# A change to a kernel

A Trainium2 kernel in raw Bass. Each change is traced through the code before it is run; then its result is given, and at the end why.

## The inputs

From the reference program:

~~~python
kernel_name = 'mk_lm_tower_d1_tok_ids256_r4_2d59cb'
~~~

The reference program's inputs, by name, type and shape:

~~~text
x: int32 [8, 1024]
L0_tok_turns: float32 [50257, 4]
L0_tok_poly_coeffs: float32 [4, 5, 64]
L0_attn_Wq: float32 [64, 512]
L0_attn_bq: float32 [512]
L0_attn_Wk: float32 [64, 512]
L0_attn_bk: float32 [512]
L0_attn_Wv: float32 [64, 512]
L0_attn_bv: float32 [512]
L0_attn_Wo: float32 [512, 64]
L0_attn_bo: float32 [64]
L0_ffn_ln1_w: float32 [64]
L0_ffn_ln2_w: float32 [64]
L0_ffn_wq: float32 [64, 64]
L0_ffn_wk: float32 [32, 64]
L0_ffn_wv: float32 [32, 64]
L0_ffn_wo: float32 [64, 64]
L0_ffn_router_w: float32 [8, 64]
L0_ffn_w1: float32 [8, 170, 64]
L0_ffn_w2: float32 [8, 64, 170]
L0_ffn_w3: float32 [8, 170, 64]
~~~

## The kernel

This version passes the check below. Parts that the changes do not touch are left out, as marked.

~~~python
import math
from contextlib import ExitStack
import concourse.bass as bass
from concourse import mybir
ALU = mybir.AluOpType
ACT = mybir.ActivationFunctionType
AX = mybir.AxisListType.X
F32 = mybir.dt.float32
BF16 = mybir.dt.bfloat16
I32 = mybir.dt.int32
P = 128
B, S, D = 8, 1024, 64
NT = B * S // P
TB = S // P
VOCAB, TURNS, DEGS = 50257, 4, 5
H = 8
NHEADS = B * H
# ... lines 18 to 21 left out
QSCALE = 1618.0 / (8.0 * 3.0)
EXPSCALE = 3.0 / (1618.0 * PHI * PHI)
TURN = C1 / (2.0 * math.pi)
EPS = 1e-5
def wait(eng, s, v):
    if not isinstance(v, int) or v > 0:
        eng.wait_ge(s, v)
# ... lines 29 to 32 left out
def embed(nc, ident, hres, xT_dram, wvo, ids, turns, coeffs, Wv, bv, Wo, bo):
    with ExitStack() as ctx:
        def sb(name, shape, dt=F32):
            return ctx.enter_context(nc.sbuf_tensor(name, shape, dt))
        def sem(name):
            return ctx.enter_context(nc.semaphore(name))
# ... lines 39 to 41 left out
        base = sb("base", [P, NT, TURNS])
        mag = sb("mag", [P, NT, TURNS])
        sgn = sb("sgn", [P, NT, TURNS])
        rnd = sb("rnd", [P, NT, TURNS])
        over = sb("over", [P, NT, TURNS])
# ... lines 47 to 62 left out
        xT = sb("xT", [D, 2, S])
        ps_a = ctx.enter_context(nc.psum_tensor("ps_a", [P, 2, 512], F32))
        ps_e = ctx.enter_context(nc.psum_tensor("ps_e", [P, 2, 512], F32))
        ps_x = ctx.enter_context(nc.psum_tensor("ps_x", [P, 2, 1024], F32))
# ... lines 67 to 77 left out
        def _(sp):
            sp.dma_start(ids_i[:], ids.rearrange("b (t p) -> (b t) p", p=P)).then_inc(ids_in, 16)
            sp.dma_start(wv1[0:D, :], Wv).then_inc(w_in, 16)
            sp.dma_start(wv1[D:D + 1, :], bv.rearrange("(a n) -> a n", a=1)).then_inc(w_in, 16)
            sp.dma_start(wo_h[:], Wo.rearrange("(h d) o -> d h o", d=D)).then_inc(w_in, 16)
            sp.dma_start(bo_all[:], bo.partition_broadcast(P)).then_inc(w_in, 16)
            sp.wait_ge(zeroed, 2)
            for j in range(4):
                sp.dma_start(coef4[32 * j:32 * j + TURNS * DEGS, j * D:(j + 1) * D],
                             coeffs.rearrange("t d o -> (t d) o")).then_inc(coef_in, 16)
            for b in range(B):
                sp.wait_ge(nT_sb, b + 1)
                sp.dma_start(xT_dram[:, b * S:(b + 1) * S], xT[:, b % 2, :]).then_inc(nT_out[b % 2], 16)
            for n in nT_out:
                sp.wait_ge(n, 16 * B // 2)
        @block.gpsimd
        def _(pool):
# ... lines 95 to 97 left out
            for t in range(NT):
                nc.gpsimd.indirect_dma_start(
                    out=base[:, t, :], out_offset=None, in_=turns[:, :],
                    in_offset=bass.IndirectOffsetOnAxis(ap=idx[:, t:t + 1], axis=0)).then_inc(got, 16)
        @block.scalar
        def _(act):
# ... lines 104 to 106 left out
            for g in range(NT // 4):
# ... lines 108 to 110 left out
                nc.scalar.activation(pwT[:, g % 2, :], ps_a[:, g % 2, 0:P], ACT.Copy).then_inc(pT_sb, 1)
            act.wait_ge(wT, 1)
            nc.scalar.activation(wvT[:, 0:4, :], ps_x[0:D, 0, 0:4 * (D + 1)].rearrange("p (h c) -> p h c", h=4),
                                 ACT.Copy).then_inc(wT_sb, 1)
            nc.scalar.activation(wvT[:, 4:8, :], ps_x[0:D, 1, 0:4 * (D + 1)].rearrange("p (h c) -> p h c", h=4),
                                 ACT.Copy).then_inc(wT_sb, 1)
            act.wait_ge(wm, 1)
            nc.scalar.activation(wvo[:], ps_a[0:D + 1, 0, :], ACT.Copy).then_inc(wm_sb, 1)
# ... lines 119 to 122 left out
            for b in range(B):
# ... lines 124 to 126 left out
                nc.scalar.activation(xT[:, b % 2, :], ps_x[0:D, b % 2, :], ACT.Copy).then_inc(nT_sb, 1)
        @block.vector
        def _(dve):
# ... lines 130 to 141 left out
            pv = pw[:, :, 0:TURNS * DEGS].rearrange("p n (t d) -> p n t d", d=DEGS)
# ... lines 143 to 176 left out
        def _(pe):
# ... lines 178 to 180 left out
            for h in range(H):
                mm = nc.tensor.transpose(ps_x[0:D, h // 4, (h % 4) * (D + 1):(h % 4 + 1) * (D + 1)],
                                         wv1[:, h * D:(h + 1) * D], ident[0:D + 1, 0:D + 1])
            mm.then_inc(wT, 1)
# ... lines 185 to 196 left out
                nc.tensor.matmul(ps_e[:, (g // 2) % 2, o:o + 4 * D], pwT[:, g % 2, :], coef4[:],
                                 start=True, stop=True).then_inc(emb, 1)
            pe.wait_ge(wT_sb, 2)
            for h in range(H):
                mm = nc.tensor.matmul(ps_a[0:D + 1, 0, h * D:(h + 1) * D], wvT[:, h, :], wo_h[:, h, :],
                                      start=True, stop=True)
            mm.then_inc(wm, 1)
            for b in range(B):
                pe.wait_ge(normed, b + 1)
                if b >= 2:
                    pe.wait_ge(nT_sb, b - 1)
                for t in range(TB):
                    mm = nc.tensor.transpose(ps_x[0:D, b % 2, t * P:(t + 1) * P], xn[:, b % 2, t, :], ident[:])
                mm.then_inc(nT, 1)
def lattice(nc, ident, hres, xT_dram, wvo, Wq, bq, Wk, bk):
    RING = 4
    with ExitStack() as ctx:
        def sb(name, shape, dt=F32):
            return ctx.enter_context(nc.sbuf_tensor(name, shape, dt))
# ... lines 216 to 224 stand in the diff
        mag = sb("mag2", [P, 4, 512])
        near = sb("near", [P, 4, 512], I32)
        att = sb("att", [P, 2, TB, S])
        nturn = sb("nturn", [P, TB, S], BF16)
        ag = sb("ag", [P, TB, S])
        work = sb("work", [P, RING, S])
        sinb = sb("sinb", [P, RING, S])
        mx = sb("mx", [P, 2, 2 * TB])
        nb = sb("nb", [P, 2, TB])
        ssum = sb("ssum", [P, TB])
        rs = sb("rs", [P, TB])
        negI = sb("negI", [P, P], BF16)
        halfpi = sb("halfpi", [P, 1])
        banks = ctx.enter_context(nc.psum_tensor("banks", [P, 7, 512], F32))
        outp = ctx.enter_context(nc.psum_tensor("outp", [P, 512], F32))
        names = ("consts loadq loadv projd qk_sb vald v_sb qk mags rounded kept factor filtered bias expd "
                 "recip weights weights2 turned xpose squared gauss agd cosd acd nned sined tmul av evac folded "
                 "outd").split()
        (consts, loadq, loadv, projd, qk_sb, vald, v_sb, qk, mags, rounded, kept, factor, filtered, bias,
         expd, recip, weights, weights2, turned, xpose, squared, gauss, agd, cosd, acd, nned, sined, tmul,
         av, evac, folded, outd) = (sem("l_" + n) for n in names)
# ... lines 246 to 263 stand in the diff
            iteration(0, 0)
            iteration(1, 1)
            with eng.Fori(1, NHEADS // 2 - 1) as i:
                iteration(2 * i, 0)
                iteration(2 * i + 1, 1)
            for t in range(NHEADS - 2, NHEADS + 2):
                iteration(t, t % 2)
        def stages(t, par, s):
            for stage in (2, 1, 0):
                g = t - stage
                if not isinstance(g, int) or 0 <= g < NHEADS:
                    yield g, (par - stage) % 2, s + STEPS * stage
        def folds(g, p):
            if isinstance(g, int):
                return g // 2
            return (g - p) // 2
        def score_bank(n):
            return banks[:, n % 3]
        def turn_pair(k):
            return banks[:, 3 + k % 2 * 2:5 + k % 2 * 2]
        def pair(t):
            return t.rearrange("p (c n) -> p c n", n=512)
        @block.sync
        def _(sp):
            def tokens(t):
# ... lines 289 to 308 stand in the diff
            load_q(2)
            load_v(0)
            with sp.Fori(3, NHEADS) as t:
                load_q(t)
                load_v(t - 2)
            load_v(NHEADS - 2)
            load_v(NHEADS - 1)
        @block.gpsimd
        def _(pool):
            nc.gpsimd.memset(x[D:D + 1, :], 1.0).then_inc(consts, 1)
            pool.wait_ge(consts, 1)
            nc.gpsimd.memset(negI[:], 0.0).then_inc(consts, 1)
            pool.wait_ge(consts, 2)
            nc.gpsimd.affine_select(out=negI[:], in_=negI[:], compare_op=ALU.not_equal, fill=-1.0,
                                    base=0, pattern=[[-1, P]], channel_multiplier=1).then_inc(consts, 1)
# ... lines 324 to 333 stand in the diff
                        if a - P3 in SINE:
                            k = SINE.index(a - P3)
                            wait(pool, sined, TB * g + k + 1)
                            wait(pool, agd, TB * (g + 1))
                            nc.gpsimd.tensor_tensor(sinb[:, k % RING], sinb[:, k % RING], ag[:, k],
                                                    ALU.mult).then_inc(tmul, 1)
                        if a - NORM in EXP and EXP.index(a - NORM) not in DVE_ROWS:
                            j = EXP.index(a - NORM)
                            held(pool, recip, TB * g + j + 1)
                            nc.gpsimd.tensor_scalar(att[:, p, j], att[:, p, j], rs[:, j:j + 1], TURN,
                                                    ALU.mult, ALU.mult).then_inc(weights, 1)
                        if a - FACT in SCORE:
                            n = SCORE.index(a - FACT)
                            held(pool, kept, NTILE * g + n + 1)
                            nc.gpsimd.tensor_scalar(mag[:, n % 4], mag[:, n % 4], 1.0, PHI,
                                                    ALU.mult, ALU.add).then_inc(factor, 1)
                        if a - RND in SCORE:
                            n = SCORE.index(a - RND)
                            held(pool, mags, NTILE * g + n + 1)
                            held(pool, kept, NTILE * g + n - 3)
                            nc.gpsimd.tensor_scalar(near[:, n % 4], mag[:, n % 4], 1.0 / 6.0, 1.0,
                                                    ALU.add, ALU.mult).then_inc(rounded, 1)
# ... lines 356 to 375 stand in the diff
                        if a == VAL + EV:
                            wait(act, vald, g + 1)
                            wait(act, av, TB * g)
                            nc.scalar.activation(vo[:], outp[:].rearrange("p (t d) -> p t d", d=D),
                                                 ACT.Copy, scale=1.0 / TURN).then_inc(v_sb, 1)
                        if a in EXP:
                            j = EXP.index(a)
                            wait(act, bias, TB * g + j + 1)
                            nc.scalar.activation(att[:, p, j], att[:, p, j], ACT.Exp,
                                                 bias=nb[:, p, j:j + 1], scale=EXPSCALE,
                                                 accum_out=ssum[:, j:j + 1]).then_inc(expd, 1)
                        if a - COS in SINE:
                            k = SINE.index(a - COS)
                            wait(act, xpose, NX * g + TB + k + 1)
                            if k < RING:
                                wait(act, agd, TB * (g + 1) - RING + k + 1)
                            else:
                                wait(act, av, TB * g + k - RING + 1)
                            nc.scalar.activation(pair(work[:, k % RING]), turn_pair(k), ACT.Sin,
                                                 bias=halfpi[:, 0:1], scale=-C2 / TURN).then_inc(cosd, 1)
                        if a - SIN in SINE:
                            k = SINE.index(a - SIN)
                            wait(act, nned, TB * g + k + 1)
                            wait(act, av, TB * g + k - RING + 1)
# ... lines 400 to 407 stand in the diff
                            else:
                                wait(act, agd, TB * g + d - RING + 1)
                            nc.scalar.activation(pair(work[:, d % RING]), turn_pair(d), ACT.Square,
                                                 scale=1.0 / TURN).then_inc(squared, 1)
                    for g, p, a in stages(t, par, s):
                        if a - ABS in SCORE:
                            n = SCORE.index(a - ABS)
                            wait(act, qk, NTILE * g + n + 1)
# ... lines 416 to 423 stand in the diff
            over_heads(act, iteration)
        @block.vector
        def _(dve):
            def iteration(t, par):
                for s in range(STEPS):
                    for g, p, a in stages(t, par, s):
                        if a - MUL in SINE:
                            k = SINE.index(a - MUL)
                            wait(dve, cosd, TB * g + k + 1)
                            nc.vector.tensor_tensor(pair(work[:, k % RING]), turn_pair(k), pair(work[:, k % RING]),
                                                    ALU.mult).then_inc(acd, 1)
                        if a in OUT:
                            half = OUT.index(a)
                            wait(dve, av, TB * g + HALF * (half + 1))
                            if p == 0:
                                nc.vector.tensor_copy(acc[:, half], outp[:]).then_inc(evac, 1)
                            else:
                                nc.vector.tensor_tensor(acc[:, half], outp[:], acc[:, half], ALU.add).then_inc(evac, 1)
                        if a == ADD and p == 1:
                            wait(dve, folded, folds(g, p) + 1)
                            hv = hres[:, bass.ds((g // H) * TB, TB), :]
                            nc.vector.tensor_tensor(hv, outp[:].rearrange("p (t d) -> p t d", d=D), hv,
                                                    ALU.add).then_inc(outd, 1)
                        if a - NORM in EXP:
                            j = EXP.index(a - NORM)
# ... lines 449 to 456 stand in the diff
                                                    ALU.mult).then_inc(agd, 1)
                        if a - NORM in EXP and EXP.index(a - NORM) in DVE_ROWS:
                            j = EXP.index(a - NORM)
                            wait(dve, recip, TB * g + j + 1)
                            nc.vector.tensor_scalar(att[:, p, j], att[:, p, j], rs[:, j:j + 1], TURN,
                                                    ALU.mult, ALU.mult).then_inc(weights2, 1)
                        if a - TURNS in EXP:
                            j = EXP.index(a - TURNS)
                            if j in DVE_ROWS:
                                wait(dve, weights2, 2 * g + j // 4 + 1)
                            else:
                                wait(dve, weights, (TB - 2) * g + j + 1 - j // 4)
                            wait(dve, nned, TB * g)
                            nc.vector.tensor_scalar(nturn[:, j], att[:, p, j], ROUND, -ROUND,
                                                    ALU.add, ALU.add).then_inc(turned, 1)
                    for g, p, a in stages(t, par, s):
                        if a - KEEP in SCORE:
                            n = SCORE.index(a - KEEP)
                            wait(dve, rounded, NTILE * g + n + 1)
                            nc.vector.scalar_tensor_tensor(mag[:, n % 4], near[:, n % 4], 1.0, mag[:, n % 4],
                                                           ALU.mult, ALU.is_gt).then_inc(kept, 1)
                        if a - FILT in SCORE:
                            n = SCORE.index(a - FILT)
                            u, cols = n // 2, slice(n % 2 * 512, (n % 2 + 1) * 512)
                            wait(dve, factor, NTILE * g + n + 1)
                            wait(dve, filtered, NTILE * g + n)
                            wait(dve, xpose, NX * (g - 1))
                            dve.nop(nofuse=True)
                            nc.vector.tensor_tensor_reduce(
                                att[:, p, u, cols], mag[:, n % 4], score_bank(n), 1.0,
                                mx[:, p, n - 1:n] if n % 2 else -3.0e38, ALU.mult, ALU.max,
                                mx[:, p, n:n + 1]).then_inc(filtered, 1)
                        if a - BIAS in SCORE and SCORE.index(a - BIAS) % 2 == 1:
                            n = SCORE.index(a - BIAS)
                            u = n // 2
                            wait(dve, filtered, NTILE * g + n + 1)
                            nc.vector.tensor_scalar(nb[:, p, u:u + 1], mx[:, p, n:n + 1], -EXPSCALE, None,
                                                    ALU.mult).then_inc(bias, 1)
# ... lines 495 to 511 stand in the diff
                wait(pe, weights2, 2 * g + half + 1)
                for c in range(2):
                    kt = 2 * k % TB + c
                    for i in range(4):
                        mm = nc.tensor.matmul(turn_pair(k)[:, c, i * P:(i + 1) * P],
                                              att[:, p, 4 * half + i, kt * P:(kt + 1) * P], ident[:],
                                              is_transpose=True, start=(i == 0), stop=(i == 3), skip_group_check=True)
                mm.then_inc(xpose, 1)
            def iteration(t, par):
                for s in range(STEPS):
                    for g, p, a in stages(t, par, s):
                        if a - RED in SINE:
                            k = SINE.index(a - RED)
                            half = k // HALF
                            wait(pe, acd, TB * g + k + 1)
                            wait(pe, turned, TB * g + 4 * half + 4)
                            for c in range(2):
                                kt = 2 * k % TB + c
                                for i in range(4):
                                    mm = nc.tensor.matmul(turn_pair(k)[:, c, i * P:(i + 1) * P],
                                                          nturn[:, 4 * half + i, kt * P:(kt + 1) * P], negI[:],
                                                          start=False, stop=True, skip_group_check=True)
                            mm.then_inc(nned, 1)
                    for g, p, a in stages(t, par, s):
                        if a in GAUSS:
                            d = GAUSS.index(a)
                            if d < 2:
                                wait(pe, sined, TB * (g - 1) + 7 + d)
                            else:
                                wait(pe, agd, TB * g + d - 1)
                            fill(g, p, d)
                        if a in SINE:
                            k = SINE.index(a)
                            if k < 2:
                                wait(pe, agd, TB * g + 7 + k)
# ... lines 547 to 560 stand in the diff
                            half = k // HALF
                            wait(pe, acd, TB * g + k + 1)
                            wait(pe, tmul, TB * g + k + 1)
                            if k == 0:
                                wait(pe, v_sb, g + 1)
                            if k == HALF:
                                wait(pe, evac, 2 * g + 1)
                            for c in range(2):
                                kt = 2 * k % TB + c
                                for term, rows in ((work, slice(0, D)), (sinb, slice(D, P))):
                                    mm = nc.tensor.matmul(outp[rows], vo[:, kt, :],
                                                          term[:, k % RING, c * 512:(c + 1) * 512],
                                                          start=(kt == 0), stop=(kt == TB - 1), skip_group_check=True)
                            mm.then_inc(av, 1)
                        if a == FOLD and p == 1:
                            wait(pe, evac, 2 * g + 2)
                            for j in range(TB):
                                mm = nc.tensor.matmul(outp[:, j * D:(j + 1) * D],
                                                      acc[:, j // 4, j % 4 * P:(j % 4 + 1) * P], stack[:],
                                                      start=True, stop=True)
                            mm.then_inc(folded, 1)
# ... lines 582 to 595 stand in the diff
NH, NKV, HD = 4, 2, 16
NE, HID = 8, 170
NC = -(-NE * HID // P)
PAIRS = [(e, j) for e in range(NE) for j in range(HID * e // P, (HID * (e + 1) - 1) // P + 1)]
LAG = 2
EPS_RMS = 1e-6
def causal(nc, ident, hres, x2, wqk4, wvT, woT, ln1, cosT, sinT):
    with ExitStack() as ctx:
        def sb(name, shape, dt=F32):
            return ctx.enter_context(nc.sbuf_tensor(name, shape, dt))
        UNITS = [(qt, h) for qt in range(TB) for h in range(NH)]
        NU = len(UNITS)
        sq = sb("c_sq", [P, NT, D])
        s1, mean, s2, var, std, rstd = (sb("c_" + n, [P, NT]) for n in ("s1", "mean", "s2", "var", "std", "rstd"))
        ms, rms, rinv = (sb("c_" + n, [P, NT]) for n in ("ms", "rms", "rinv"))
        lnw = sb("lnw1", [D, 1])
        wqk = sb("c_wqk", [D, 4, P])
        wv = sb("c_wv", [D, NKV * HD])
        wo = sb("c_wo", [D, D])
        cs = sb("c_cs", [P, S])
        sn = sb("c_sn", [P, S])
# ... lines 617 to 619 left out
        xsT = sb("c_xsT", [D, S])
        q_r = sb("c_q", [P, S])
        q_h = sb("c_qh", [P, 2, NH, S])
        k_r = sb("c_k", [P, 2, S])
        own = sb("c_own", [P, NH])
        q_s = sb("c_qs", [P, S])
        k_s = sb("c_ks", [P, S])
        v = sb("c_v", [P, 2, TB * NKV * HD])
        pr = sb("c_pr", [P, 4, S])
        prT = sb("c_prT", [P, 4, S])
# ... lines 630 to 633 left out
        yT = sb("c_yT", [D, S])
        sc = ctx.enter_context(nc.psum_tensor("c_sc", [P, 2, S], F32))
        pt = ctx.enter_context(nc.psum_tensor("c_pt", [P, 3, 512], F32))
        yp = ctx.enter_context(nc.psum_tensor("c_yp", [P, 512], F32))
        names = ("w_in consts wmul ln sqd rooted scaled xT xT_sb proj cosd sind roped pt_done pt_sb sc_done vd v_sb "
                 "maxed expd yd summed spread recip ynorm wo_add").split()
        (w_in, consts, wmul, ln, sqd, rooted, scaled, xT, xT_sb, proj, cosd, sind, roped, pt_done, pt_sb, sc_done,
# ... lines 641 to 644 left out
        PIECES = {9: "x", 13: "p0", 15: "p1", 17: "p2", 19: "p3", 21: "v"}
        SEQUENCE = [x for n in range(NU) for x in [n] + ([PIECES[n]] if n in PIECES else [])]
        SLOT = {kind: i % 2 for i, kind in enumerate(PIECES.values())}
        assert all(SEQUENCE.index(kind) % 2 == s for kind, s in SLOT.items()) and len(SEQUENCE) % 2 == 0
        def score_slot(n):
            return SEQUENCE.index(n) % 2
        def parts(n):
            return UNITS[n][0] // 4 + 1
        def uses(first, last):
            o = []
            for n in range(NU if not last else APPLY_AT + 5):
                m = n - TURN_AT
                if (m >= 0 and not last) or (m < 0 and not first):
# ... lines 658 to 668 left out
        def use(b, what):
            if isinstance(b, int):
                return FIRST.index(what) + 1 if b == 0 else NR * b - SHORT + (LAST if b == B else RING).index(what) + 1
            return NR * b - SHORT + RING.index(what) + 1
        def bank(b, what):
            k = use(b, what) if isinstance(b, int) else RING.index(what) + 1 - SHORT
# ... lines 675 to 696 left out
        def _(sp):
            for dst, src in ((wqk[:], wqk4), (wv[:], wvT), (wo[:], woT), (cs[:], cosT), (sn[:], sinT),
                             (lnw[:], ln1.rearrange("(p a) -> p a", a=1))):
                sp.dma_start(dst, src).then_inc(w_in, 16)
            sp.wait_ge(w_in, 96)
        @block.gpsimd
        def _(pool):
            for tile, fill, n in ((mask, -1e30, 0), (one, 1.0, 2)):
                nc.gpsimd.memset(tile[:], 0.0).then_inc(consts, 1)
                pool.wait_ge(consts, n + 1)
                nc.gpsimd.affine_select(out=tile[:], in_=tile[:],
                                        compare_op=ALU.is_ge if tile is mask else ALU.not_equal, fill=fill,
                                        base=0, pattern=[[-1, P]], channel_multiplier=1).then_inc(consts, 1)
            nc.gpsimd.memset(own[:], 1.0).then_inc(consts, 1)
            for n, (base, sign) in enumerate(((0, 1), (31, -1))):
                pool.wait_ge(consts, 5 + n)
                nc.gpsimd.affine_select(out=own[:], in_=own[:], compare_op=ALU.is_ge, fill=0.0, base=base,
                                        pattern=[[-32 * sign, NH]], channel_multiplier=sign).then_inc(consts, 1)
            pool.wait_ge(consts, 7)
# ... lines 716 to 725 left out
            def body(b, par):
                if exists(b - 1):
                    held(pool, pt_sb, use(b, ("w",)))
                    xv = x2[:, bass.ds((b - 1) * TB, TB), :]
                    hv = hres[:, bass.ds((b - 1) * TB, TB), :]
# ... lines 731 to 735 left out
        def _(act):
# ... lines 737 to 744 left out
            def tokens_out(b):
# ... lines 746 to 748 left out
                nc.scalar.activation(xsT[:], sc[0:D, SLOT["x"]], ACT.Copy).then_inc(xT_sb, 1)
            def values_out(b, par):
                wait(act, vd, b + 1)
                nc.scalar.activation(v[:, par], sc[:, SLOT["v"], 0:TB * NKV * HD], ACT.Copy).then_inc(v_sb, 1)
            tokens_out(0)
            values_out(0, 0)
            def body(b, par):
                for n in range(steps(b)):
                    if exists(b):
# ... lines 758 to 761 left out
                        nc.scalar.activation(pr[:, n % 4, 0:w], sc[:, score_slot(n), 0:w], ACT.Exp,
                                             bias=nm[:, par, n:n + 1], scale=1.0,
# ... lines 764 to 770 left out
        def _(dve):
            dve.wait_ge(w_in, 96)
            nc.vector.tensor_scalar(wqk[:, 0:2], wqk[:, 0:2], lnw[:, 0:1], 1.0 / math.sqrt(HD),
                                    ALU.mult, ALU.mult).then_inc(wmul, 1)
            nc.vector.tensor_scalar(wqk[:, 2:4], wqk[:, 2:4], lnw[:, 0:1], None, ALU.mult).then_inc(wmul, 1)
# ... lines 776 to 798 left out
            def scale_tokens(b):
                wait(dve, xT, b)
                nc.vector.tensor_tensor(xs[:], x2[:, bass.ds(b * TB, TB), :],
                                        rinv[:, bass.ds(b * TB, TB)].unsqueeze(2).to_broadcast([P, TB, D]),
# ... lines 803 to 812 left out
            def body(b, par):
                for n in range(steps(b)):
# ... lines 815 to 845 left out
                    if n == WO_AT and exists(b - 1):
                        wait(dve, pt_done, use(b, ("w",)))
                        xv = x2[:, bass.ds((b - 1) * TB, TB), :]
# ... lines 849 to 852 left out
        def _(pe):
            pe.wait_ge(wmul, 3)
            pe.wait_ge(consts, 7)
# ... lines 856 to 862 left out
            def piece(b, kind):
                if kind == "x":
                    wait(pe, scaled, b + 1)
                    pe.nop(nofuse=True)
                    for t in range(TB):
                        mm = nc.tensor.transpose(sc[0:D, SLOT["x"], t * P:(t + 1) * P], xs[:, t, :], ident[:])
                    mm.then_inc(xT, 1)
                elif kind == "v":
                    for t in range(TB):
                        mm = nc.tensor.matmul(sc[:, SLOT["v"], t * NKV * HD:(t + 1) * NKV * HD],
                                              xsT[:, t * P:(t + 1) * P], wv[:], start=True, stop=True)
                    mm.then_inc(vd, 1)
                else:
# ... lines 876 to 878 left out
                    for c in range(2):
                        mm = nc.tensor.matmul(sc[:, SLOT[kind], c * 512:(c + 1) * 512], wqk[:, int(kind[1])],
                                              xsT[:, c * 512:(c + 1) * 512], start=True, stop=True)
                    mm.then_inc(proj, 1)
            PREPARE = list(PIECES.values())
            for u, kind in enumerate(PREPARE):
# ... lines 885 to 887 left out
            def body(b, par):
                last = {score_slot(n): (b - 1, n) for n in (NU - 2, NU - 1)}
                if isinstance(b, int) and b == 0:
                    last = {SLOT[kind]: (0, kind) for kind in ("p3", "v")}
                for n in range(steps(b)):
                    if exists(b):
# ... lines 894 to 896 left out
                        freed(*last[score_slot(n)])
# ... lines 898 to 906 left out
                        last[score_slot(n)] = (b, n)
                    if n in PIECES and pieces(b):
                        freed(*last[SLOT[PIECES[n]]])
                        pe.nop(nofuse=True)
                        piece(b + 1, PIECES[n])
                        last[SLOT[PIECES[n]]] = (b + 1, PIECES[n])
                    tb, tn = at(b, n, TURN_AT)
                    if exists(tb):
                        wait(pe, expd, NU * tb + tn + 1)
                        for g in range(parts(tn)):
# ... lines 917 to 919 left out
                            for i in range(min(UNITS[tn][0] + 1 - 4 * g, 4)):
                                mm = nc.tensor.transpose(bank(*what)[:, i * P:(i + 1) * P],
                                                         pr[:, tn % 4, (4 * g + i) * P:(4 * g + i + 1) * P], ident[:])
                            mm.then_inc(pt_done, 1)
                    if n == YT_AT and exists(b - 1):
                        for i in range(2):
# ... lines 926 to 928 left out
                            for t in range(4):
                                mm = nc.tensor.transpose(bank(b, ("y", i))[0:D, t * P:(t + 1) * P],
                                                         y[:, 4 * i + t, :], ident[:])
                            mm.then_inc(pt_done, 1)
                    if n == WO_AT and exists(b - 1):
                        wait(pe, pt_sb, use(b, ("y", 1)))
                        pe.nop(nofuse=True)
                        for t in range(TB):
                            mm = nc.tensor.matmul(bank(b, ("w",))[:, t * D:(t + 1) * D], yT[:, t * P:(t + 1) * P],
                                                  wo[:], start=True, stop=True)
                        mm.then_inc(pt_done, 1)
                    ab, an = at(b, n, APPLY_AT)
                    if exists(ab):
# ... lines 942 to 948 left out
                        for kt in range(qt + 1):
                            col = kt * NKV * HD + h // (NH // NKV) * HD
                            mm = nc.tensor.matmul(yp[:, an * HD:(an + 1) * HD], prT[:, an % 4, kt * P:(kt + 1) * P],
                                                  v[:, vpar, col:col + HD], start=(kt == 0), stop=(kt == qt),
                                                  skip_group_check=True)
                        mm.then_inc(yd, 1)
            assert RING.index(("y", 1)) >= RING.index(("w",)) - 3
            over_batches(pe, body)
def experts(nc, ident, hres, x3, router, w1T, w3T, w2T, ln2, out):
    with ExitStack() as ctx:
        def sb(name, shape, dt=F32):
            return ctx.enter_context(nc.sbuf_tensor(name, shape, dt))
# ... lines 961 to 967 left out
        xp = sb("e_xp", [P, 2, 2, S], BF16)
        xparts = sb("e_xparts", [P, 2, S], BF16)
        xrest = sb("e_xrest", [P, S])
# ... lines 971 to 974 left out
        xT = sb("e_xT", [P, S])
# ... lines 976 to 982 left out
        hh = sb("e_hh", [P, NC, S])
        wout = sb("e_wout", [P, 2, TB, D])
        hp = ctx.enter_context(nc.psum_tensor("e_hp", [P, 3, 2, 512], F32))
# ... lines 986 to 990 left out
        NU = 2 * NC
# ... lines 992 to 994 left out
        PIECES = {4: "x", 8: "l"}
        SEQUENCE = [x for n in range(NU) for x in [n] + ([PIECES[n]] if n in PIECES else [])]
        SLOT = {x: i % 3 for i, x in enumerate(SEQUENCE)}
        assert len(SEQUENCE) % 3 == 0
        def at(b, n, table):
            for e, m in enumerate(table):
# ... lines 1001 to 1018 left out
        def _(sp):
            for dst, src in ((rt[:], router), (w1[0:D], w1T), (w1[D:P], w1T), (w3[0:D], w3T), (w3[D:P], w3T), (w2[:], w2T),
                             (lnw[0:D], ln2.rearrange("(p a) -> p a", a=1)), (lnw[D:P], ln2.rearrange("(p a) -> p a", a=1))):
                sp.dma_start(dst, src).then_inc(w_in, 16)
            sp.wait_ge(w_in, 128)
            def store(b):
                wait(sp, added, NE * (b + 1))
                sp.dma_start(out_v[bass.ds(b, 1)].rearrange("a p t d -> (a p) t d"),
                             hres[:, bass.ds(b * TB, TB), :]).then_inc(out_dma, 16)
            store(0)
            with sp.Fori(1, B) as b:
                store(b)
            sp.wait_ge(out_dma, 16 * B)
        @block.gpsimd
        def _(pool):
            nc.gpsimd.iota(rank_i[:], pattern=[[0, TB], [-1, NE]], base=NE, channel_multiplier=0).then_inc(ranked, 1)
            def add(b):
                for e in range(NE):
                    held(pool, woutd, NE * b + e + 1)
                    held(pool, added, NE * b + e)
                    hv = hres[:, bass.ds(b * TB, TB), :]
# ... lines 1040 to 1044 left out
        def _(act):
# ... lines 1046 to 1048 left out
            def tokens_out(b, par):
# ... lines 1050 to 1052 left out
                nc.scalar.activation(xT[:], hp[:, SLOT["x"]].rearrange("p a n -> p (a n)"),
                                     ACT.Copy).then_inc(xT_sb, 1)
# ... lines 1055 to 1071 left out
        def _(dve):
# ... lines 1073 to 1077 left out
            up, low = slice(0, D), slice(D, P)
            for i, w in enumerate((w1, w3)):
# ... lines 1080 to 1099 left out
            def scale_tokens(b):
                wait(dve, xTd, b)
                for twice in range(2):
                    nc.vector.tensor_tensor(xs[:, :, twice], x3[:, bass.ds(b * TB, TB), :],
                                            rinv[:, bass.ds(b * TB, TB)].unsqueeze(2).to_broadcast([P, TB, D]),
# ... lines 1105 to 1193 left out
        def _(pe):
# ... lines 1195 to 1203 left out
            def piece(b, par, kind):
                if kind == "x":
# ... lines 1206 to 1208 left out
                    for t in range(TB):
                        mm = nc.tensor.transpose(tv[:, t * P:(t + 1) * P], xs[:, t].rearrange("p a d -> p (a d)"),
                                                 ident[:])
                    mm.then_inc(xTd, 1)
                else:
                    wait(pe, xT_sb, b + 1)
                    pe.nop(nofuse=True)
                    for t in range(TB):
                        mm = nc.tensor.matmul(hp[:, SLOT["l"], 0, t * NE:(t + 1) * NE],
                                              xT[0:D, t * P:(t + 1) * P], rt[:], start=True, stop=True)
                    mm.then_inc(logit, 1)
            piece(0, 0, "x")
            piece(0, 0, "l")
            def body(b, par):
                if isinstance(b, int) and b == 0:
                    last = {SLOT[kind]: (0, kind) for kind in PIECES.values()}
                else:
                    last = {SLOT[n]: (b - 1, n) for n in range(NU - 3, NU)}
                if exists(b):
                    wait(pe, xsplit, 5 * (b + 1))
                for n in range(steps(b)):
                    if exists(b):
                        if SLOT[n] in last:
                            freed(*last[SLOT[n]])
                        pe.nop(nofuse=True)
                        cols = slice(n % 2 * 512, (n % 2 + 1) * 512)
                        rows = slice(n // 2 * P, (n // 2 + 1) * P)
                        for w in range(2):
                            for i, j in ((0, 0), (1, 0), (2, 1)):
                                mm = nc.tensor.matmul(hp[:, SLOT[n], w], wp[:, w, i, rows], xp[:, par, j, cols],
                                                      start=(i == 0), stop=(i == 2))
                        mm.then_inc(hpd, 1)
                        last[SLOT[n]] = (b, n)
                    if n in PIECES and pieces(b):
                        freed(*last[SLOT[PIECES[n]]])
                        piece(b + 1, 1 - par, PIECES[n])
                        last[SLOT[PIECES[n]]] = (b + 1, PIECES[n])
                    for eb, e in at(b, n, DOWN):
                        if exists(eb):
# ... lines 1248 to 1250 left out
                            mine = [(i, j) for i, (x, j) in enumerate(PAIRS) if x == e]
                            for t in range(TB):
                                for i, j in mine:
                                    mm = nc.tensor.matmul(op[:, e % 2, t * D:(t + 1) * D],
                                                          hh[:, j, t * P:(t + 1) * P], w2[:, i],
                                                          start=(i == mine[0][0]), stop=(i == mine[-1][0]))
                            mm.then_inc(opd, 1)
            over_batches(pe, body)
def tower(nc, a, out):
    with ExitStack() as ctx:
        ident = ctx.enter_context(nc.sbuf_tensor("ident", [P, P], F32))
        hres = ctx.enter_context(nc.sbuf_tensor("hres", [P, NT, D], F32))
        wvo = ctx.enter_context(nc.sbuf_tensor("wvo", [D + 1, H * D], F32))
        xT_dram = nc.dram_tensor("xT_dram", (D, B * S), F32, kind="Internal").ap()
# ... lines 1265 to 1282 left out
def _laid_out(inputs):
# ... lines 1284 to 1295 left out
    freqs = _np.outer(_np.arange(S, dtype=_np.float32), inv_freq)
    cos, sin = _np.zeros((P, S), _np.float32), _np.zeros((P, S), _np.float32)
# ... lines 1298 to 1307 left out
    for i, (e, j) in enumerate(PAIRS):
# ... lines 1309 to 1318 left out
def kernel(**inputs):
# ... lines 1320 to 1330 left out
    out = nc.dram_tensor("out", (B, S, D), _mybir.dt.float32, kind="ExternalOutput").ap()
# ... lines 1332 to 1334 left out
~~~

## The check

Each version is built for the chip and then run in the instruction-level simulator with its race detector on. The run must end, and the outputs must be finite and agree with the reference within bounds. A version can fail by a data race, a semaphore race, a deadlock, NaN or inf, wrong values, a read of memory that it has not written, or a refusal by the build. The simulator fills memory that was never written with NaN and refuses most reads of bytes that still belong to an earlier tile.

## Change 1, to the kernel above

~~~diff
--- before.py
+++ after.py
@@ -216,9 +216,9 @@
         def sem(name):
             return ctx.enter_context(nc.semaphore(name))
         x = sb("x", [D + 1, S])
-        wqk = sb("wqk", [D + 1, P])
+        wqk = sb("wqk", [D + 1, P + D])
         qT = sb("qT", [P, 2, S])
-        kT = sb("kT", [P, 2, S])
+        kT = sb("kT", [P, 2, S // 2])
         acc = sb("acc", [P, 2, 512])
         stack = sb("stack", [P, D])
         vo = sb("vo", [P, TB, D])
@@ -246,18 +246,19 @@
         NTILE = 2 * TB
         NX = 2 * TB
         HALF = TB // 2
-        STEPS = 44
-        SCORE = [0, 1, 6, 8, 10, 13, 15, 18, 19, 21, 26, 28, 29, 33, 35, 38]
-        ABS, RND, KEEP, FACT, FILT, BIAS = 1, 1, 2, 3, 4, 6
-        EXP = [STEPS + o for o in [4, 5, 7, 8, 9, 13, 15, 16]]
-        GAUSS = [STEPS + o for o in [12, 13, 15, 17, 18, 20, 22, 26]]
-        SINE = [STEPS + o for o in [28, 30, 32, 35, 36, 39, 41, 43]]
-        AV = [STEPS + o for o in [34, 37, 39, 42, 49, 51, 53, 58]]
+        STEPS = 88
+        SCORE = [0, 2, 12, 16, 20, 26, 30, 36, 38, 42, 52, 56, 58, 66, 70, 76]
+        ABS, RND, KEEP, FACT, FILT, BIAS = 2, 2, 4, 6, 8, 12
+        EXP = [STEPS + o for o in [8, 10, 14, 16, 18, 26, 30, 32]]
+        GAUSS = [STEPS + o for o in [24, 26, 30, 34, 36, 40, 44, 52]]
+        SQ, GEXP, AG = 2, 3, 5
+        SINE = [STEPS + o for o in [56, 60, 64, 70, 72, 78, 82, 86]]
+        AV = [STEPS + o for o in [68, 74, 78, 84, 98, 102, 106, 116]]
         OUT = (AV[HALF - 1] + 1, AV[-1] + 1)
-        FOLD, ADD = OUT[1] + 1, OUT[1] + 2
-        PROJ, VAL, EV = (17, 23), 31 + STEPS, 2
-        COS, MUL, RED, SIN, P3 = 1, 1, 3, 3, 4
-        NORM, TURNS = 1, 3
+        FOLD, ADD = OUT[1] + 1, OUT[1] + 3
+        PROJ, VAL, EV = (34, 40, 46), 62 + STEPS, 3
+        COS, MUL, RED, SIN, P3 = 2, 3, 5, 6, 8
+        NORM, TURNS = 2, 6
         DVE_ROWS = (TB // 2 - 1, TB - 1)
         block = ctx.enter_context(nc.Block())
         def over_heads(eng, iteration):
@@ -289,20 +290,21 @@
                 return xT_dram[:, bass.ds((t // H) * S, S)]
             def load_q(t):
                 if isinstance(t, int):
-                    wait(sp, projd, 2 * t)
+                    wait(sp, projd, 3 * t)
                 else:
                     wait(sp, vald, t - 2)
                 h = t % H
                 sp.dma_start(x[0:D, :], tokens(t)).then_inc(loadq, 16)
-                sp.dma_start(wqk[0:D, 0:D], Wq[:, bass.ds(h * D, D)]).then_inc(loadq, 16)
-                sp.dma_start(wqk[0:D, D:P], Wk[:, bass.ds(h * D, D)]).then_inc(loadq, 16)
-                sp.dma_start(wqk[D:D + 1, 0:D], bq.rearrange("(a n) -> a n", a=1)[:, bass.ds(h * D, D)]).then_inc(loadq, 16)
-                sp.dma_start(wqk[D:D + 1, D:P], bk.rearrange("(a n) -> a n", a=1)[:, bass.ds(h * D, D)]).then_inc(loadq, 16)
+                for c, (w, b) in enumerate(((Wq, bq), (Wq, bq), (Wk, bk))):
+                    cols = slice(c * D, (c + 1) * D)
+                    sp.dma_start(wqk[0:D, cols], w[:, bass.ds(h * D, D)]).then_inc(loadq, 16)
+                    sp.dma_start(wqk[D:D + 1, cols],
+                                 b.rearrange("(a n) -> a n", a=1)[:, bass.ds(h * D, D)]).then_inc(loadq, 16)
             def load_v(t):
                 if isinstance(t, int) and t + 3 > NHEADS:
                     wait(sp, vald, t)
                 else:
-                    wait(sp, projd, 2 * (t + 3))
+                    wait(sp, projd, 3 * (t + 3))
                 sp.dma_start(x[0:D, :], tokens(t)).then_inc(loadv, 16)
             load_q(0)
             load_q(1)
@@ -324,10 +326,6 @@
             nc.gpsimd.memset(halfpi[:], math.pi / 2).then_inc(consts, 1)
             pool.wait_ge(consts, 4)
             nc.gpsimd.tensor_tensor(stack[:], ident[:, 0:D], ident[:, D:P], ALU.add).then_inc(consts, 1)
-            pool.wait_ge(consts, 5)
-            nc.gpsimd.memset(qT[:], 0.0).then_inc(consts, 1)
-            pool.wait_ge(consts, 6)
-            nc.gpsimd.memset(kT[:], 0.0).then_inc(consts, 1)
             def iteration(t, par):
                 for s in range(STEPS):
                     for g, p, a in stages(t, par, s):
@@ -356,20 +354,21 @@
             over_heads(pool, iteration)
         @block.scalar
         def _(act):
-            act.wait_ge(consts, 7)
+            act.wait_ge(consts, 5)
             def projections(g, p, c):
-                wait(act, projd, 2 * g + c + 1)
+                wait(act, projd, 3 * g + c + 1)
                 if c == 0:
                     wait(act, qk, NTILE * (g - 1))
-                cols = slice(c * 512, (c + 1) * 512)
-                rows = slice(p * D, (p + 1) * D)
-                nc.scalar.activation(qT[rows, p, cols], outp[0:D], ACT.Copy, scale=QSCALE).then_inc(qk_sb, 1)
-                nc.scalar.activation(kT[rows, p, cols], outp[D:P], ACT.Copy).then_inc(qk_sb, 1)
-            projections(0, 0, 0)
-            projections(0, 0, 1)
+                if c == 2:
+                    nc.scalar.activation(kT[:, p], outp[:], ACT.Copy).then_inc(qk_sb, 1)
+                else:
+                    nc.scalar.activation(qT[:, p, c * 512:(c + 1) * 512], outp[:], ACT.Copy,
+                                         scale=QSCALE).then_inc(qk_sb, 1)
+            for c in range(3):
+                projections(0, 0, c)
             def iteration(t, par):
                 for s in range(STEPS):
-                    for c in range(2):
+                    for c in range(3):
                         if s == PROJ[c] + EV and (not isinstance(t, int) or t + 1 < NHEADS):
                             projections(t + 1, 1 - par, c)
                     for g, p, a in stages(t, par, s):
@@ -400,8 +399,8 @@
                             nc.scalar.activation(pair(sinb[:, k % RING]), turn_pair(k), ACT.Sin,
                                                  scale=2.0 * math.pi * (1.0 - 2.0 ** -22)).then_inc(sined, 1)
                     for g, p, a in stages(t, par, s):
-                        if a - 1 in GAUSS:
-                            d = GAUSS.index(a - 1)
+                        if a - SQ in GAUSS:
+                            d = GAUSS.index(a - SQ)
                             wait(act, xpose, NX * g + d + 1)
                             if d < RING:
                                 wait(act, av, TB * g - RING + d + 1)
@@ -416,8 +415,8 @@
                             wait(act, filtered, NTILE * g + n - 3)
                             nc.scalar.activation(mag[:, n % 4], score_bank(n), ACT.Abs).then_inc(mags, 1)
                     for g, p, a in stages(t, par, s):
-                        if a - 1 in GAUSS:
-                            d = GAUSS.index(a - 1)
+                        if a - GEXP in GAUSS:
+                            d = GAUSS.index(a - GEXP)
                             wait(act, squared, TB * g + d + 1)
                             nc.scalar.activation(work[:, d % RING], work[:, d % RING], ACT.Exp,
                                                  scale=-1.0 / PHI).then_inc(gauss, 1)
@@ -449,8 +448,8 @@
                             wait(dve, expd, TB * g + j + 1)
                             nc.vector.reciprocal(rs[:, j:j + 1], ssum[:, j:j + 1]).then_inc(recip, 1)
                     for g, p, a in stages(t, par, s):
-                        if a - 2 in GAUSS:
-                            d = GAUSS.index(a - 2)
+                        if a - AG in GAUSS:
+                            d = GAUSS.index(a - AG)
                             wait(dve, gauss, TB * g + d + 1)
                             wait(dve, tmul, TB * (g - 1) + d + 1)
                             nc.vector.tensor_tensor(pair(ag[:, d]), turn_pair(d), pair(work[:, d % RING]),
@@ -495,17 +494,23 @@
             over_heads(dve, iteration)
         @block.tensor
         def _(pe):
-            pe.wait_ge(consts, 7)
+            pe.wait_ge(consts, 5)
             def project(g, p, c):
-                wait(pe, loadq, 80 * (g + 1))
+                wait(pe, loadq, 112 * (g + 1))
                 if c == 0:
                     wait(pe, evac, 2 * (g - 2))
                     wait(pe, outd, folds(g - 2, p))
                 else:
-                    wait(pe, qk_sb, 4 * g + 2)
-                nc.tensor.matmul(outp[:], wqk[:], x[:, c * 512:(c + 1) * 512], start=True, stop=True).then_inc(projd, 1)
-            project(0, 0, 0)
-            project(0, 0, 1)
+                    wait(pe, qk_sb, 3 * g + c)
+                if c == 2:
+                    for half in range(2):
+                        mm = nc.tensor.matmul(outp[half * D:(half + 1) * D], wqk[:, P:P + D],
+                                              x[:, half * 512:(half + 1) * 512], start=True, stop=True)
+                else:
+                    mm = nc.tensor.matmul(outp[:], wqk[:, 0:P], x[:, c * 512:(c + 1) * 512], start=True, stop=True)
+                mm.then_inc(projd, 1)
+            for c in range(3):
+                project(0, 0, c)
             def fill(g, p, k):
                 half = k // HALF
                 wait(pe, weights, (TB - 2) * g + (TB // 2 - 1) * (half + 1))
@@ -547,14 +552,15 @@
                             else:
                                 wait(pe, sined, TB * g + k - 1)
                             fill(g, p, k)
-                        if a in SCORE:
+                        if a in SCORE and SCORE.index(a) % 2 == 0:
                             n = SCORE.index(a)
-                            if n < 2:
-                                wait(pe, qk_sb, 4 * (g + 1))
-                            wait(pe, filtered, NTILE * g + (n - 2 if n >= 3 else (0, -2, -1)[n]))
-                            nc.tensor.matmul(score_bank(n), qT[:, p, (n // 2) * P:(n // 2 + 1) * P],
-                                             kT[:, p, (n % 2) * 512:(n % 2 + 1) * 512],
-                                             start=True, stop=True).then_inc(qk, 1)
+                            if n == 0:
+                                wait(pe, qk_sb, 3 * (g + 1))
+                            wait(pe, filtered, NTILE * g + n - 1)
+                            for c in range(2):
+                                rows = slice(c * D, (c + 1) * D)
+                                nc.tensor.matmul(score_bank(n + c), qT[rows, p, (n // 2) * P:(n // 2 + 1) * P],
+                                                 kT[rows, p], start=True, stop=True).then_inc(qk, 1)
                     for g, p, a in stages(t, par, s):
                         if a in AV:
                             k = AV.index(a)
@@ -582,14 +588,14 @@
                         if a == VAL:
                             wait(pe, loadv, 16 * (g + 1))
                             last = isinstance(g, int) and g + 2 >= NHEADS
-                            wait(pe, qk_sb, 4 * NHEADS if last else 4 * (g + 3))
+                            wait(pe, qk_sb, 3 * NHEADS if last else 3 * (g + 3))
                             wait(pe, evac, 2 * g)
                             wait(pe, outd, folds(g, p))
                             for j in range(TB):
                                 mm = nc.tensor.matmul(outp[:, j * D:(j + 1) * D], x[:, j * P:(j + 1) * P],
                                                       wvo[:, bass.ds((g % H) * D, D)], start=True, stop=True)
                             mm.then_inc(vald, 1)
-                    for c in range(2):
+                    for c in range(3):
                         if s == PROJ[c] and (not isinstance(t, int) or t + 1 < NHEADS):
                             project(t + 1, 1 - par, c)
             over_heads(pe, iteration)
~~~

### Trace

1. The hunks in order.
- `wqk` grows to `[D+1, P+D]`; `kT` shrinks to `[P, 2, 512]`.
- The step table: `STEPS` 44 to 88, most offsets stretched, three `PROJ` steps, new names `SQ`, `GEXP`, `AG`.
- `load_q`: seven DMAs per head on `loadq`; `projd` waits go from 2 to 3 per head.
- The gpsimd block loses the memsets of `qT` and `kT`; `consts` now ends at 5.
- The scalar block: three evacuations of `outp`, one `qk_sb` each; Gaussian stages use the new names.
- The vector block: `AG` replaces 2.
- The tensor block: three projections per head, with c == 2 as two matmuls on halves of `outp`.
- The score matmuls go in pairs, contracting over 64 rows, into `score_bank(n)` and `score_bank(n + 1)`, with one `filtered` wait per pair.
- `VAL` waits on 3 per head, and the last loop has three projections.

2. Constants. The printed gpsimd increments are `x` row, `negI`, `affine_select`, `halfpi`, `stack`: five. `act.wait_ge(consts, 5)` and `pe.wait_ge(consts, 5)` match. The removed waits 5 and 6 guarded only the removed memsets.

3. Is every byte of `qT` and `kT` written without the memsets? Columns 0:64 and 64:128 of `wqk` both hold Wq, so `outp` for c = 0, 1 holds q in rows 0-63 and again in 64-127. The scalar engine copies all 128 rows to `qT[:, p, c*512:...]`. For c = 2, `outp[0:64]` holds k of tokens 0-511 and `outp[64:128]` tokens 512-1023, copied to `kT[:, p]`. All bytes a score matmul reads are written. The contraction of c-th 64 rows gives q against the c-th key half, which is what tile n + c needs. The two projection matmuls have `start=True` in different quadrants of one bank; the clearing is per bank and quadrant, so neither harms the other.

4. DMA counts. One load of `x` plus 3 × 2 for `wqk` is 7 × 16 = 112, equal to `wait(pe, loadq, 112 * (g + 1))`. `load_q(1)` waits `projd` 3, all reads of head 0. `load_v(t - 2)` in the loop waits 3(t + 1), the reads of head t. `load_q(t)` waits `vald` t - 2, set by the last reader of the previous `x` contents. These close.

5. `outp` between projections. c = 0 gives `qk_sb` 3g + 1 and c = 1 waits for exactly that; c = 2 waits 3g + 2. `VAL` of g waits 3(g + 3), head g + 2 fully evacuated, and head t + 1 is projected at steps 34, 40, 46 of iteration t = g + 1, before step 62. In stage 2, `FOLD` is step 118 - 88 = 30 and `ADD` is 32 of that iteration, before the c = 0 projection at 34, with the `outd` wait kept. Closed. `qT`/`kT` slot reuse: `wait(act, qk, NTILE * (g - 1))` covers all reads by head g - 2.

6. Can the stretched schedule lock? The pair n at step `SCORE[n]` waits for tile n - 2 to be filtered. Vector steps of that filter: n = 2 at 12 needs tile 0 at 8; n = 4 at 20 needs tile 2 at 20; n = 6 at 30 needs tile 4 at 28; n = 8 at 38 needs tile 6 at 38; n = 12 at 58 needs tile 10 at 60. In the last, vector work up to 60 includes MUL k = 0 at 59, fed by COS at 58 and `fill` at PE step 56, already issued. Nothing seen there needs PE work past 58. n = 14 at 70 needs tile 12 at 66. No cycle found.

7. Bank reuse inside a head. Banks are n % 3. For the pair (4, 5): banks 1 and 2, last used by tiles 1 and 2. The wait is `filtered` ≥ 16g + 3, so tiles 0, 1, 2 are done. For (14, 15): banks 2 and 0, last used by 11 and 12; the wait of 13 covers both. For (2, 3): banks 2 and 0; bank 0 was tile 0, and bank 2 was tile 14 of the previous head; 16g + 1 covers both. All in order.

8. Bank reuse across heads. The pair (0, 1) writes banks 0 and 1. Tile 15 of head g - 1 sits in bank 15 % 3 = 0 and tile 13 in bank 1. Bank 0 is thus free at `filtered` = 16g. The new line is `wait(pe, filtered, NTILE * g + n - 1)`, which at n = 0 is 16g - 1: tiles 0 to 14 only. The old tuple `(0, -2, -1)[n]` asked for 16g at n = 0. Does another wait supply the missing order?

9. Steady state first. In iteration t the filter of tile 15 is at vector step 76 + 8 = 84. PE at step 82 + 5 = 87 runs RED for k = 6 of head t - 1 and waits `acd`, raised by the vector MUL at step 85, behind that filter in the FIFO. So from head 1 to head 2 onward an incidental wait covers the gap.

10. Head 0 to head 1. In iteration 0 the stages yield only g = 0 (`0 <= g < NHEADS`), so no RED, AV or GAUSS work exists. PE after step 70 (tiles 14, 15) has nothing more until iteration 1 step 0. There the g = 0 stage has a = 88, below `GAUSS[0]` = 112. The pair then waits `qk_sb` ≥ 6, raised by the scalar engine at steps 37, 43, 49, well before, and `filtered` ≥ 15. Tile 14's filter raises 15; it depends on `factor` 15, not on tile 15's Abs or filter.

11. Hence PE may write bank 0, all 128 partitions, as soon as tile 14 is filtered, while the vector `tensor_tensor_reduce` of tile 15 reads `score_bank(15)`, the same bank 0. That filter is next among the vector's filters, so overlap is likely in time too. The Trainium skill's PSUM page says a TensorE write and a VectorE read of one bank and quadrant at once is a collision with wrong data. Nothing orders the pair.

12. Remaining places. Row tiles: the paired score matmuls use rows 0-63 and 64-127 but go to different banks (n % 3 against (n + 1) % 3), so the different-row-tile rule is kept within each pair. `mag` slots n % 4 keep `filtered` ≥ 16g + n - 3 at Abs. SBUF use falls. Operands of 64 rows start at 0 and 64, legal.

13. Weighing: values, counts and written bytes hold, and no cycle appears. The wait at n = 0 is one short, and at the first head boundary no other wait replaces it. The forecast is a data race on score bank 0, between the tile 0 matmul of head 1 and the filter read of tile 15 of head 0.

Verdict before the run: it fails with a data race (chance of passing: 5 in 100).

### Result

The version failed with a data race.

~~~text
PsumBankConflict: PSUM bank conflict (core 0): PE WRITE(banks) and the earlier Activation READ(banks) both use PSUM bank 0, partitions 0-31, and nothing orders them: the earlier instruction is Activation instruction #53 and engine PE is only synchronized with Activation instructions through #52.
Prior Instruction I-1933 : ACT Activation wait:S[l_filtered]>=12 out=[dt.float32@mag2_set+1536:[[2048, 128], [1, 512]]] in=[dt.float32@banks_set:[[3584, 128], [1, 512]], 0, 1, 0] func=ActivationFunctionType.Abs  update:S[l_mags]++1
Current Instruction I-4549 :  PE Matmult wait:S[l_filtered]>=15 out=[dt.float32@banks_set:[[3584, 128], [1, 512]]] in=[dt.float32@kT_set+512:[[1024, 64], [1, 512]], dt.float32@qT_set+1024:[[2048, 64], [1, 128]]] start_tensor_calc=True stop_tensor_calc=True tile_size=(64, 128) tile_position=(0, 0)  update:S[l_qk]++1
~~~

## Trying a fix

Step 8 found it: at n = 0 the new wait gives PE the message's `l_filtered` >= 15 for head 1. Activation #53 is the Abs read of tile 15 in bank 0, ordered only by count 16. The patch restores NTILE * g there; later pairs keep n - 1.

~~~diff
--- before.py
+++ after.py
@@ -557,5 +557,5 @@
                             if n == 0:
                                 wait(pe, qk_sb, 3 * (g + 1))
-                            wait(pe, filtered, NTILE * g + n - 1)
+                            wait(pe, filtered, NTILE * g + max(n - 1, 0))
                             for c in range(2):
                                 rows = slice(c * D, (c + 1) * D)
~~~

Count 16g includes the filter of tile 15, which follows its Abs through `mags`, `rounded`, `kept` and `factor`, so both readers of bank 0 precede the next head's pair. That filter sits at vector step 84 and needs nothing from PE's next iteration, so no cycle arises. Head 0 still skips the wait. No space or increment changes. The remaining risk is another race that the first one hid in the stretched schedule. Chance of passing: 88 in 100.

The patched version passed the check.

The run confirms that count 16g at `n == 0` suffices in the simulator; the patched version was not run on a chip. The chain from Abs to filter passes through `held` in the gpsimd block, whose definition is among the left-out lines; the argument takes it to be a wait for at least the given count, and the pass agrees with that. The patch cures the fault and keeps the change's paired score matmuls. PE can no longer start the next head's first pair before the filter of tile 15, which is the order that the reuse of bank 0 needs. The recount of the later pairs shows no other place to mend.

## Why change 1 failed

The deciding rule is the Trainium skill's PSUM page: two engines on one bank and quadrant at once collide, and colliding reads mostly come back wrong. A matmul that lands before the read does harm too, since it replaces tile 15's scores, and nothing in the failing version prevents either case at this boundary. Before the change, the tuple `(0, -2, -1)[n]` gave 16g at `n` = 0 and protected the bank.

The trace in hindsight. The forecast was right. Step 8 decided it, and step 10 placed it at the boundary from head 0 to head 1, which fits the `kT_set+512` operand, slot p = 1. Steps 11 and 13 name the vector filter of tile 15 as the reader, while the message names the earlier Abs of the same tile. Step 10 had already listed "tile 15's Abs or filter" as uncovered. The filter pair follows from the same short wait, but the message does not name it.

The patched version's pass supports the closings of steps 3 to 7 on written bytes, counts, lockup and other banks in the simulator. The steady-state cover of step 9 was not run separately.

To carry over. When matmuls over rotating PSUM banks are regrouped, recompute each group's reuse wait from the last readers of every bank that it writes, across the head boundary too. Here 16 tiles over three banks put the previous head's last tile in the first bank. Test it at the first head boundary, where no other stage's waits fill in.
